# A change to a kernel

A Trainium2 kernel in raw Bass. Each change is traced through the code before it is run; then its result is given, and at the end why.

## The inputs

From the reference program:

~~~python
kernel_name = 'mk_cond_seq_d4_seqx_r8_1e5165'
~~~

The reference program's inputs, by name, type and shape:

~~~text
x: float32 [2, 512, 144]
cond_1152: float32 [2, 144]
L0_cond_w_adaln: float32 [144, 864]
L0_cond_b_adaln: float32 [864]
L0_cond_w_qkv: float32 [144, 432]
L0_cond_b_qkv: float32 [432]
L0_cond_w_proj: float32 [144, 144]
L0_cond_b_proj: float32 [144]
L0_cond_w_gate: float32 [144, 4]
L0_cond_w1: float32 [4, 144, 576]
L0_cond_b1: float32 [4, 576]
L0_cond_w2: float32 [4, 576, 144]
L0_cond_b2: float32 [4, 144]
L1_cond_w_mod: float32 [144, 864]
L1_cond_b_mod: float32 [864]
L1_cond_w_qkv: float32 [144, 432]
L1_cond_b_qkv: float32 [432]
L1_cond_g_q: float32 [9]
L1_cond_g_k: float32 [9]
L1_cond_w_proj: float32 [144, 144]
L1_cond_b_proj: float32 [144]
L1_cond_w1: float32 [144, 576]
L1_cond_b1: float32 [576]
L1_cond_w2: float32 [576, 144]
L1_cond_b2: float32 [144]
L2_cond_W_qkv: float32 [144, 432]
L2_cond_b_qkv: float32 [432]
L2_cond_W_proj: float32 [144, 144]
L2_cond_b_proj: float32 [144]
L2_cond_W_fc1: float32 [144, 576]
L2_cond_b_fc1: float32 [576]
L2_cond_W_fc2: float32 [576, 144]
L2_cond_b_fc2: float32 [144]
L2_cond_W_ada: float32 [144, 864]
L2_cond_b_ada: float32 [864]
L3_cond_P: float32 [144, 64]
L3_cond_W: float32 [2016, 144]
L3_cond_b: float32 [2016]
~~~

## The kernel

This version passes the check below. Parts that the changes do not touch are left out, as marked.

~~~python
from contextlib import ExitStack
import concourse.bass as bass
from concourse import mybir
F32 = mybir.dt.float32
F32R = mybir.dt.float32r
I32 = mybir.dt.int32
ALU = mybir.AluOpType
ACT = mybir.ActivationFunctionType
AX = mybir.AxisListType
RMAX = bass.bass_isa.ReduceOp.max
P = 128
B, N, C = 2, 512, 144
NH, HD = 16, 9
T = N // P
CR = C - P
LAYERS, EXPERTS, TOP_K = 3, 4, 2
FF = 4 * C
FT = FF // P
# ... lines 19 to 21 left out
GRP = 4
G = NH // GRP
# ... lines 24 to 26 left out
VW = HD + 1
BLOCKS = LAYERS * B
STEPS = T * NH
GSTEPS = T * GRP
# ... lines 31 to 38 left out
S = 64
NSKEW = S * (S - 1) // 2
VP = 126
VT = NSKEW // VP
# ... lines 43 to 47 left out
def mlps_of(block):
    layer, b = divmod(block, B)
    return range(EXPERTS * b, EXPERTS * b + EXPERTS) if layer == 0 else [EXPERTS * B + block - B]
def mlp_item(m):
    return 1 + m if m < 2 else m + 2 if m <= EXPERTS * B else m + 3
LAYER_ITEM = [0, 3, EXPERTS * B + 3]
# ... lines 54 to 60 stand in the diff
        out += [("mods", 1, 1)]
    if block == 2:
        out += [("mods", 2, 0), ("prep", LAYER_ITEM[2])]
    if block == 3:
        out += [("mods", 2, 1)]
    if 1 <= block < BLOCKS - 1:
        out += [("norm", block + 1, "msa"), ("qkv", block + 1)]
    if block == BLOCKS - 1:
        out += [("norm", block - 1, "x"), ("rotate", 0)]
    return out
def after_attention(block):
    out = [("norm", block, "o"), ("proj", block), ("norm", block, "mlp")]
    if block // B == 0:
        out.append(("gate", block))
# ... lines 75 to 107 stand in the diff
def max_tiles(step):
    at = sum(MAX_SHARE[:step % GSTEPS])
    return [divmod(i, GRP) for i in range(at, at + MAX_SHARE[step % GSTEPS])]
class Banks:
    def __init__(self, banks, drained):
        self.banks, self.drained, self.n = banks, drained, 0
    def take(self):
        before, i = divmod(self.n, len(self.banks))
        self.n += 1
        return self.banks[i], self.drained[i], before
def idle(ring, stage):
    for n in BANKS_OF[stage]:
        for _ in range(n):
            ring.take()
        yield
class Tally:
    def __init__(self):
        self.n = {}
    def next(self, name):
        self.n[name] = self.n.get(name, 0) + 1
        return self.n[name]
def build(nc, a, out):
    with ExitStack() as ctx:
        def sb(name, shape, dt=F32):
            return ctx.enter_context(nc.sbuf_tensor(name, shape, dt))
        def bank(name):
            return ctx.enter_context(nc.psum_tensor(name, [P, 512], F32))
        def sem(name):
            return ctx.enter_context(nc.semaphore(name))
# ... lines 137 to 165 left out
        qk_gain = sb("qk_gain", [P, 2, HD])
        qk_sq = sb("qk_sq", [P, 2 * NH, HD])
        qk_mean = sb("qk_mean", [P, 2 * NH])
        qk_var = sb("qk_var", [P, 2 * NH])
        qk_rstd = sb("qk_rstd", [P, 2 * NH])
        qs_tok = sb("qs_tok", [P, NH, 32], F32R)
        ks_tok = sb("ks_tok", [P, NH, 32], F32R)
# ... lines 173 to 179 stand in the diff
        o_tok = sb("o_tok", [P, 2, T, C])
        gated = sb("gated", [P, 2, C])
        logits = sb("logits", [P, T, EXPERTS])
# ... lines 183 to 188 left out
        e_row = moe[:, 0:B, :]
        y_out = moe[:, :, :].rearrange("p (n t) c -> p n t c", n=2)
        g_raw = sb("g_raw", [P, 2, N])
# ... lines 192 to 197 stand in the diff
        v_row = sb("v_row", [B * VT, VP])
        p_nat = sb("p_nat", [P, S])
        p_nat_d = sb("p_nat_d", [CR, S])
# ... lines 201 to 232 left out
        gain_in = sem("gain_in")
# ... lines 234 to 298 left out
        block = ctx.enter_context(nc.Block())
        @block.sync
        def _(sp):
            def load_item(i):
                if i == 0:
                    sp.wait_ge(s["zeroed"], 1)
                else:
                    sp.wait_ge(s["weights_ready"], i)
                for dst, src in item_dmas[i]:
                    sp.dma_start(dst, src).then_inc(item_in, 16)
            def load_ada(l):
                if l:
                    sp.wait_ge(s["mods_part"], 4 * l)
                w, b = [("L0_cond_w_adaln", "L0_cond_b_adaln"), ("L1_cond_w_mod", "L1_cond_b_mod"),
                        ("L2_cond_W_ada", "L2_cond_b_ada")][l]
                sp.dma_start(ada_a[:, :], a[w][0:P, :]).then_inc(ada_in, 16)
                sp.dma_start(ada_d[0:CR, :], a[w][P:C, :]).then_inc(ada_in, 16)
                sp.dma_start(ada_d[CR:CR + 1, :], a[b].rearrange("(o n) -> o n", o=1)).then_inc(ada_in, 16)
            def load_w(i):
                if i >= 2:
                    sp.wait_ge(s["v_summed"], WCH * (i - 1))
                sp.dma_start(w_rows[:, i % 2, :, :],
                             a["L3_cond_W"].rearrange("(t p) c -> p t c", p=VP)[:, WCH * i:WCH * (i + 1), :])\
                    .then_inc(w_in[i % 2], 16)
# ... lines 323 to 329 left out
            load_ada(0)
            for b in range(B):
# ... lines 332 to 352 stand in the diff
            flat = v_scratch.rearrange("(b t) p -> b (t p)", b=B)
            off = 0
# ... lines 355 to 363 left out
            for n in range(2 * B):
                b, pair = divmod(n, 2)
                sp.wait_ge(s["y_ready"], n + 1)
                sp.dma_start(out[b].rearrange("(t p) c -> p t c", p=P)[:, 2 * pair:2 * pair + 2, :],
                             y_out[:, n % 2, :, :]).then_inc(y_stored[n % 2], 16)
            for i in range(2):
                sp.wait_ge(y_stored[i], 32)
        @block.gpsimd
        def _(pool):
            ring, mring, seen = ring_d(), ring_m(), Tally()
            done = [0]
            def link(ins):
                done[0] += 1
                ins.then_inc(s["pool_done"], 1)
                pool.wait_ge(s["pool_done"], done[0])
# ... lines 379 to 391 left out
            link(pool.affine_select(out=lower[:, :, :], in_=lower[:, :, :], compare_op=ALU.is_gt, fill=0.0, base=0,
                                    pattern=[[1, EXPERTS], [-1, EXPERTS]], channel_multiplier=0))
# ... lines 394 to 400 stand in the diff
            done[0] += SQUARINGS
            pool.memset(skew[:, :, :], 0.0).then_inc(s["consts_ready"], 1)
            def prep(i):
# ... lines 404 to 430 left out
            def norm(blk, kind):
                b, l = blk % B, blk // B
                mv = mod[:, b, l % 2, :, :]
                first = 0 if kind == "msa" else 3
                if kind == "o":
                    pool.wait_ge(s["o_taken"], G * (blk + 1))
                    if seen.n.get("norm", 0):
                        pool.wait_ge(s["h_turned"], T * seen.n["norm"])
                seen.next("norm")
                for t in range(T):
                    if kind != "o":
                        pool.wait_ge(s["xn_ready"], seen.next("xn_ready"))
                    tile = h_tok[:, t, 0:C]
                    d2 = h_tok[:, t, P + 32:P + DW].rearrange("p (r w) -> p r w", r=2)[:, :, 0:CR]
                    src = h_tok[:, t, P:C]
# ... lines 446 to 456 left out
            def qkv(blk):
                for slot in range(2 + T):
                    ring.take(), ring.take()
                    if 1 <= slot <= T:
                        t = slot - 1
                        heads = lambda at: qkv_tok[:, t, at:at + C].rearrange("p (h d) -> p h d", d=HD)
                        pool.wait_ge(s["hi_ready"], 3 * seen.next("hi_ready"))
# ... lines 464 to 468 left out
            def mlp(m, blk):
# ... lines 470 to 475 left out
            def solver(step):
                if step[0] in SOLVER_BANK:
                    mring.take()
                if step[0] == "scale":
                    pool.wait_ge(s["norm_in"], 1)
                    pool.partition_all_reduce(rs_norm[:, 1, :], rs_norm[:, 0, :], S, RMAX).then_inc(s["norm_out"], 1)
            walk = {"norm": norm, "qkv": qkv, "mlp": mlp}
            def side(todo):
                for st in todo:
                    if st[0] == "prep":
                        prep(*st[1:])
                    else:
                        yield from walk[st[0]](*st[1:]) if st[0] in walk else idle(ring, st[0])
            for _ in side(HEAD):
# ... lines 490 to 496 stand in the diff
            for _ in side(TAIL):
                pass
        @block.scalar
        def _(act):
            ring, mring, seen = ring_d(), ring_m(), Tally()
# ... lines 502 to 505 left out
            def exps(n):
                if n >= PROBS and n % GRP == 0:
                    act.wait_ge(s["pv_done"], (n - PROBS) // GRP + 1)
# ... lines 509 to 511 left out
            def o_copy(grp):
                act.wait_ge(s["pv_done"], T * (grp + 1))
                act.activation(o_t[:, :], o_bank[:, :], ACT.Copy).then_inc(s["o_copied"], 1)
            def norm(blk, kind):
# ... lines 516 to 518 left out
                act.wait_ge(s["h_turned"], T * seen.next("norm"))
                act.activation(h_hi[:, :], a_bank[:, :], ACT.Copy).then_inc(s["h_hi_ready"], 1)
                act.activation(h_d[:, :], d_bank[0:DW, :], ACT.Copy).then_inc(s["h_hi_ready"], 1)
                yield
            def qkv(blk):
                copied = []
                for slot in range(2 + T):
                    taken = ring.take(), ring.take()
                    if slot < 2:
                        copied += [(drained, before + 1) for _, drained, before in taken]
                        for i, (bk, drained, _) in enumerate(taken):
                            act.wait_ge(s["qkv_full"], seen.next("qkv_full"))
                            act.activation(qkv_tok[:, 2 * slot + i, :], bk[:, 0:3 * C], ACT.Copy).then_inc(drained, 1)
# ... lines 532 to 539 stand in the diff
                        tile = qkv_tok[:, t, :]
                        heads = lambda at: tile[:, at:at + C].rearrange("p (h d) -> p h d", d=HD)
                        places = lambda to: to[:, :, 0:3 * HD].rearrange("p h (w d) -> p h w d", w=3)
                        if blk // B == 1:
                            act.wait_ge(s["qk_normed"], seen.next("qk_normed"))
                        else:
                            act.wait_ge(*copied[t])
                        if seen.n.get("stack_turned", 0):
                            act.wait_ge(s["stack_turned"], 2 * seen.n.get("stack", 0))
                        seen.next("stack")
                        act.activation(v_aug[:, blk % 2, t, 0:NH * VW].rearrange("p (h w) -> p h w", w=VW)[:, :, 0:HD],
                                       heads(2 * C), ACT.Copy).then_inc(s["hi_ready"], 1)
# ... lines 552 to 556 left out
            def gate(blk):
                ring.take()
                yield
                act.wait_ge(s["gate_shifted"], seen.next("gate_shifted"))
                act.activation(cw[:, :, :], logits[:, :, :], ACT.Exp).then_inc(s["gate_exp"], 1)
                yield
            def mlp(m, blk):
                for f in range(FT + 1):
                    bk, drained, _ = ring.take()
                    n = seen.next("up_full")
                    act.wait_ge(s["up_full"], n)
                    if n > 2:
                        act.wait_ge(s["g_lo_ready"], n - 2)
# ... lines 570 to 579 stand in the diff
                    full = seen.next("solver_full")
                if step[0] == "v_rows":
                    act.wait_ge(drained, before + 1)
                    act.dma_start(v_scratch, v_row[:, :]).then_inc(scratch_in, 16)
                elif step[0] == "p_load":
                    act.wait_ge(s["solver_full"], full)
                    act.activation(q_rows[:, :], bk[0:S, 0:C], ACT.Copy).then_inc(drained, 1)
            walk = {"norm": norm, "qkv": qkv, "gate": gate, "mlp": mlp}
# ... lines 588 to 603 stand in the diff
                if n < BLOCKS * STEPS:
                    exps(n)
                if n // GSTEPS + 1 < BLOCKS * G:
# ... lines 607 to 614 left out
        def _(dve):
            ring, mring, seen = ring_d(), ring_m(), Tally()
            done = [0]
            def link(ins):
# ... lines 619 to 624 stand in the diff
                    link(dve.scalar_tensor_tensor(out=t, in0=v, scalar=-0.5, in1=y, op0=ALU.mult, op1=ALU.mult))
                    link(dve.tensor_tensor(t, t, y, ALU.mult))
                    link(dve.scalar_tensor_tensor(out=y, in0=t, scalar=1.5, in1=y, op0=ALU.add, op1=ALU.mult))
# ... lines 628 to 639 left out
            def take_max(grp, t, j):
                bk, drained, _ = mring.take()
                dve.wait_ge(s["max_full"], seen.next("max_full"))
                dve.tensor_reduce(row_max[:, grp % 2, t, MAXROW + 32 * j:MAXROW + 32 * j + 1], bk[:, :], AX.X, ALU.max).then_inc(drained, 1)
            def place_max(grp):
                bk, drained, before = mring.take()
                q = q_t[:, grp // G % 2, grp % G, :]
                dve.wait_ge(s["max_turned"], grp + 1)
                dve.scalar_tensor_tensor(out=q, in0=bk[:, :], scalar=-1.0, in1=q.bitcast(F32), op0=ALU.mult,
                                         op1=ALU.add).then_inc(drained, 1)
                dve.wait_ge(drained, before + 1)
            def o_normalise(grp):
                dve.wait_ge(s["o_turned"], grp + 1)
# ... lines 653 to 658 left out
            def mods(l, b):
                for half in range(2):
                    bk, drained, before = ring.take()
                    dve.wait_ge(s["mods_full"], seen.next("mods_full"))
                    src = bk[:, 0:3 * C].rearrange("p (v c) -> p v c", v=3)
                    dst = mod[:, b, l % 2, 3 * half:3 * half + 3, :]
                    dve.tensor_copy(dst[:, 0:3:2, :], src[:, 0:3:2, :]).then_inc(s["mods_part"], 1)
                    dve.tensor_scalar(dst[:, 1, :], src[:, 1, :], 1.0, None, ALU.add).then_inc(drained, 1)
                    dve.wait_ge(drained, before + 1)
                    dve.wait_ge(s["mods_part"], seen.next("mods_part"))
                yield
            def norm(blk, kind):
                b = blk % B
                if kind != "o":
                    if kind == "msa" and blk < B:
                        dve.wait_ge(x_in[b], 16)
                    if kind != "x":
# ... lines 676 to 681 stand in the diff
                        done[0] += T
                        dve.wait_ge(s["dve_done"], done[0])
                        link(dve.tensor_scalar(nwt[:, 1, 0:T], mean_var[:, :, 1], EPS, None, ALU.add))
                        rsqrt(rstd[:, :], nwt[:, 1, 0:T], nwt[:, 0, 0:T])
                    if seen.n.get("norm", 0):
                        dve.wait_ge(s["h_turned"], T * seen.n["norm"])
# ... lines 688 to 696 left out
                        ins.then_inc(s["xn_ready"], 1)
                seen.next("norm")
# ... lines 699 to 707 stand in the diff
            def qkv(blk):
                l, copied = blk // B, []
                for slot in range(2 + T):
                    taken = ring.take(), ring.take()
                    if slot < 2:
                        copied += [(drained, before + 1) for _, drained, before in taken]
                    if slot < T and l == 1:
                        t = slot
                        if blk == B and t == 0:
                            dve.wait_ge(gain_in, 32)
# ... lines 718 to 724 stand in the diff
                        link(dve.tensor_reduce(qk_var[:, :], qk_sq[:, :, :], AX.X, ALU.add))
                        link(dve.tensor_scalar(qk_var[:, :], qk_var[:, :], 1.0 / HD, EPS, ALU.mult, ALU.add))
                        rsqrt(qk_rstd[:, :], qk_var[:, :], nwt[:, 0, :])
                        link(dve.tensor_tensor(qk, qk, wide(qk_rstd[:, :]), ALU.mult))
                        g4 = qkv_tok[:, t, 0:2 * C].rearrange("p (w h d) -> p w h d", w=2, d=HD)
# ... lines 730 to 741 stand in the diff
                gv = mod[:, b, l % 2, vector, :].unsqueeze(1).to_broadcast([P, 2, C])
                dve.tensor_tensor(gated[:, :, :], bk[:, 0:2 * C].rearrange("p (t c) -> p t c", t=2), gv, ALU.mult)\
                    .then_inc(drained, 1)
                dve.wait_ge(drained, before + 1)
                xs = x_tok[:, b * T + t0:b * T + t0 + 2, :]
                link(dve.tensor_tensor(xs, xs, gated[:, :, :], ALU.add))
            def proj(blk):
                for pair in range(2):
                    bk, drained, before = ring.take()
                    dve.wait_ge(s["proj_full"], seen.next("proj_full"))
                    residual(bk, drained, before, blk, 2 * pair, 2)
                yield
            def gate(blk):
                bk, drained, before = ring.take()
                dve.wait_ge(s["gate_full"], seen.next("gate_full"))
                dve.tensor_copy(logits[:, :, :], bk[:, 0:T * EXPERTS].rearrange("p (t e) -> p t e", t=T))\
                    .then_inc(drained, 1)
                dve.wait_ge(drained, before + 1)
# ... lines 760 to 775 left out
                dve.wait_ge(s["gate_exp"], seen.next("gate_exp"))
# ... lines 777 to 782 left out
            def mlp(m, blk):
                for f in range(FT + 1):
                    _, drained, before = ring.take()
                    n = seen.next("g_raw_ready")
                    dve.wait_ge(drained, before + 1)
                    if f < FT:
                        dve.tensor_tensor(g_lo[:, f, :], g_raw[:, (n - 1) % 2, :], g_hi[:, f, :].bitcast(F32),
                                          ALU.subtract).then_inc(s["g_lo_ready"], 1)
                    else:
# ... lines 792 to 800 stand in the diff
                        for i in range(2):
                            t = 2 * pair + i
                            src, w = bk[:, i * C:(i + 1) * C], cw[:, t, e:e + 1]
# ... lines 804 to 811 left out
                        dve.wait_ge(drained, before + 1)
                    else:
                        residual(bk, drained, before, blk, 2 * pair, 5)
                    if blk // B == 0 and e == EXPERTS - 1 and pair == 1:
                        b, l = blk % B, blk // B
                        gv = mod[:, b, l % 2, 5, :].unsqueeze(1).to_broadcast([P, T, C])
# ... lines 818 to 824 stand in the diff
                    bk, drained, before = ring.take()
                    dve.wait_ge(s["proj_full"], seen.next("proj_full"))
                    dve.tensor_copy(gated[:, :, :], bk[:, 0:2 * C].rearrange("p (t c) -> p t c", t=2))\
                        .then_inc(drained, 1)
                    dve.wait_ge(drained, before + 1)
# ... lines 830 to 832 left out
                    dve.tensor_tensor(y_out[:, n % 2, :, :], gated[:, :, :], x_tok[:, t0:t0 + 2, :], ALU.add)\
                        .then_inc(s["y_ready"], 1)
                    dve.wait_ge(s["y_ready"], n + 1)
# ... lines 836 to 845 stand in the diff
                    dve.wait_ge(drained, before + 1)
                if kind == "v":
                    t = step[1]
# ... lines 849 to 858 left out
                elif kind == "v_rows":
                    dve.wait_ge(s["solver_full"], full)
                    dve.wait_ge(p_in, 64)
                    dve.tensor_tensor(v_row[:, :], bk[0:B * VT, 0:VP], vb_row[:, :], ALU.add).then_inc(drained, 1)
                elif kind == "mgs":
# ... lines 864 to 867 left out
                    dve.tensor_tensor_reduce(out=bc_sq[:, :], in0=bc_row[:, :], in1=bc_row[:, :], scale=1.0, scalar=0.0,
                                             op0=ALU.mult, op1=ALU.add, accum_out=s_small[:, 3:4])\
                        .then_inc(s["dve_done"], 1)
                    dve.tensor_tensor_reduce(out=bc_scr[0:S, :], in0=q_rows[:, :], in1=bc_row[:, :], scale=1.0,
# ... lines 872 to 878 stand in the diff
                                           ALU.mult, ALU.mult))
                    drain(dve.scalar_tensor_tensor(out=q_rows[:, :], in0=bc_row[:, :], scalar=s_small[:, 2:3],
                                                   in1=q_rows[:, :], op0=ALU.mult, op1=ALU.add))
# ... lines 882 to 888 left out
                elif kind == "lu":
                    j = step[1]
                    dve.wait_ge(s["solver_full"], full)
                    w = bk[0:S, j:j + 1]
                    link(dve.tensor_scalar(s_sign[:, j:j + 1], w, 0.0, 2.0, ALU.is_ge, ALU.mult))
# ... lines 894 to 900 stand in the diff
                                           ALU.mult, ALU.mult))
                    drain(dve.scalar_tensor_tensor(out=lu[:, :], in0=bk[0:S, 0:S], scalar=s_small[:, 2:3],
                                                   in1=lu[:, :], op0=ALU.mult, op1=ALU.add))
# ... lines 904 to 919 left out
                elif kind == "scale":
# ... lines 921 to 933 left out
                    dve.scalar_tensor_tensor(out=rot[:, :, 0, :], in0=skew_b[:, :, :], scalar=-1.0 / TAYLOR,
                                             in1=eyes, op0=ALU.mult, op1=ALU.add).then_inc(s["rot_ready"], 1)
# ... lines 936 to 967 left out
            walk = {"mods": mods, "norm": norm, "qkv": qkv, "proj": proj, "gate": gate, "mlp": mlp,
                    "rotate": rotate}
# ... lines 970 to 980 stand in the diff
                grp = n // GSTEPS
                if n % GSTEPS == 5 and grp > 0:
                    o_normalise(grp - 1)
                maxima = list(max_tiles(n)) if grp + 1 < BLOCKS * G else []
# ... lines 985 to 996 stand in the diff
                    place_max(grp + 1)
            o_normalise(BLOCKS * G - 1)
            for _ in side(TAIL):
                pass
        @block.tensor
        def _(pe):
            ring, mring, seen = ring_d(), ring_m(), Tally()
# ... lines 1004 to 1006 left out
            def take(r):
                bk, drained, before = r.take()
                if before:
                    pe.wait_ge(drained, before)
                return bk, (drained, before + 1)
# ... lines 1012 to 1020 left out
            def scores(n):
                grp, kt, j = n // GSTEPS, n % GSTEPS // GRP, n % GRP
                par, g = grp // G % 2, grp % G
                rows = slice(32 * j, 32 * j + 32)
                if n % GSTEPS == 0:
                    pe.wait_ge(*placed[grp])
# ... lines 1027 to 1030 left out
            def max_scores(grp, t, j):
                par, g = grp // G % 2, grp % G
                rows = slice(32 * j, 32 * j + 32)
                if grp % G == 0 and t == 0 and j == 0:
                    for w in stacks[grp // G]:
                        pe.wait_ge(*w)
                bk, _ = take(mring)
                pe.matmul(bk[:, :], q_t[rows, par, g, t * P:(t + 1) * P], k_t[rows, par, g, :],
                          start=True, stop=True).then_inc(s["max_full"], 1)
            def max_turn(grp):
                for i in range(M_BANKS):
# ... lines 1042 to 1048 stand in the diff
                par, g = grp // G % 2, grp % G
                pe.wait_ge(s["probs_ready"], GRP * (quad + 1))
                if kt == 0 and grp > 0:
                    pe.wait_ge(s["o_taken"], grp)
                for j in range(GRP):
                    at = (g * GRP + j) * VW
# ... lines 1055 to 1058 left out
            def o_turn(grp):
                pe.wait_ge(s["o_copied"], grp + 1)
# ... lines 1061 to 1063 left out
            def mods(l, b):
# ... lines 1065 to 1073 left out
            def norm(blk, kind):
# ... lines 1075 to 1079 left out
                for t in range(T):
# ... lines 1081 to 1084 left out
                    pe.transpose(d_bank[0:DW, cols], h_tok[:, t, P:P + DW], ident[:, :]).then_inc(s["h_turned"], 1)
# ... lines 1086 to 1092 left out
            def qkv(blk):
                l = blk // B
                stacks[blk] = []
                for slot in range(2 + T):
# ... lines 1097 to 1104 left out
                    else:
                        (qb, q_done), (kb, k_done) = take(ring), take(ring)
                        seen.next("stack_ready")
# ... lines 1108 to 1116 stand in the diff
            def pair_linear(bk, pair, parts, signal):
                for i in range(2):
                    ins = linear(bk[:, i * C:(i + 1) * C], h_tile(2 * pair + i), *parts)
                ins.then_inc(signal, 1)
            def proj(blk):
# ... lines 1122 to 1129 left out
            def gate(blk):
# ... lines 1131 to 1139 left out
            def mlp(m, blk):
                i = m % 2
                for f in range(FT + 1):
# ... lines 1143 to 1146 left out
                    c = slice(f * P, (f + 1) * P)
                    pe.matmul(bk[:, :], ff_hi[:, i, c], h_hi[:, :], start=True, stop=False)
                    pe.matmul(bk[:, :], ff_hi[:, i, c], h_lo[:, :], start=False, stop=False)
# ... lines 1150 to 1173 stand in the diff
                    h_wait()
                    pe.wait_ge(*m_ready[b])
# ... lines 1176 to 1188 stand in the diff
                                       ident[0:VP, 0:VP])
                elif kind == "p_load":
                    pe.wait_ge(p_in, 64)
                    pe.transpose(bk[0:S, 0:P], p_nat[:, :], ident[:, :])
                    ins = pe.transpose(bk[0:S, P:C], p_nat_d[:, :], ident[0:CR, 0:CR])
                elif kind in ("mgs", "lu"):
                    j = step[1]
                    src = q_rows[:, :] if kind == "mgs" else lu[:, :]
                    if kind == "lu" and j == 0:
                        pe.wait_ge(s["col_done"], 1)
                    else:
                        pe.wait_ge(*last[chain])
# ... lines 1201 to 1206 left out
                elif kind == "taylor":
                    if step[1] == TAYLOR - 1:
                        pe.wait_ge(s["rot_ready"], 1)
                    else:
                        pe.wait_ge(*last[chain])
# ... lines 1212 to 1214 left out
                elif kind == "turned":
                    pe.wait_ge(*last[chain])
                    for b in range(B):
                        ins = pe.transpose(bk[0:S, b * S:(b + 1) * S], rot[:, b, 0, :], ident[0:S, 0:S])
                elif kind == "square":
                    pe.wait_ge(*last[chain])
                    for b in range(B):
                        for r in range(2):
                            at = (2 * b + r) * S
# ... lines 1224 to 1230 left out
                elif kind == "m":
                    b = step[1]
                    if b == 0:
                        pe.wait_ge(*last[chain])
# ... lines 1235 to 1238 left out
                last[chain] = ready
            walk = {"mods": mods, "norm": norm, "qkv": qkv, "proj": proj, "gate": gate, "mlp": mlp,
                    "rotate": rotate}
# ... lines 1242 to 1252 stand in the diff
                grp = n // GSTEPS
                scores(n)
# ... lines 1255 to 1270 stand in the diff
                pass
def kernel(**inputs):
# ... lines 1273 to 1285 left out
~~~

## The check

Each version is built for the chip and then run in the instruction-level simulator with its race detector on. The run must end, and the outputs must be finite and agree with the reference within bounds. A version can fail by a data race, a semaphore race, a deadlock, NaN or inf, wrong values, a read of memory that it has not written, or a refusal by the build. The simulator fills memory that was never written with NaN and refuses most reads of bytes that still belong to an earlier tile.

## Change 1, to the kernel above

~~~diff
--- before.py
+++ after.py
@@ -54,7 +54,7 @@
 def stages(block):
     out = []
     if block == 0:
-        out += [("mods", 0, 1), ("norm", 1, "msa"), ("qkv", 1), ("prep", 1), ("prep", 2), ("mods", 1, 0), ("prep", 3)]
+        out += [("norm", 1, "msa"), ("qkv", 1), ("prep", 1), ("prep", 2), ("mods", 1, 0), ("prep", 3)]
     if block >= 1:
         out += after_attention(block - 1)
     if block == 1:
@@ -75,33 +75,49 @@
     for m in mlps_of(block):
         out.append(("mlp", m, block))
     return out
-HEAD = [("mods", 0, 0), ("prep", 0), ("norm", 0, "msa"), ("qkv", 0)]
+HEAD = [("mods", 0, 0), ("mods", 0, 1), ("prep", 0), ("norm", 0, "msa"), ("qkv", 0)]
 TAIL = after_attention(BLOCKS - 1) + [("norm", BLOCKS - 1, "x"), ("rotate", 1)]
 WOVEN = [st for block in range(BLOCKS) for st in stages(block)]
 BANKS_OF = {"prep": (), "mods": (2,), "norm": (0, 2, 0), "qkv": (2, 2, 2, 2, 2, 2), "proj": (2,), "gate": (1, 0),
-            "mlp": (5, 1, 1), "rotate": (2,)}
-def due(n):
-    block, step = divmod(n, STEPS)
-    total = sum(len(BANKS_OF[s[0]]) for s in stages(block))
-    first, last = (0 if block == 0 else 4), (STEPS if block == BLOCKS - 1 else STEPS - GSTEPS - 2)
-    upto = lambda u: total * max(0, min(u - first, last - first)) // (last - first)
-    return upto(step + 1) - upto(step)
-QR_CHAIN = [("v", t) for t in range(VT)] + [("v_rows",), ("p_load",)]
-QR_CHAIN += [("mgs", j) for j in range(S)] + [("unit_cols",)]
+            "mlp": (7, 0), "rotate": (2,)}
+ROOM = {"prep": (), "mods": (1,), "norm": (4, 1, 2), "qkv": (2, 2, 2, 2, 2, 2), "proj": (2,), "gate": (2, 1),
+        "mlp": (1, 1), "rotate": (1,)}
+def slot_steps():
+    steps = [0] * (BLOCKS * STEPS)
+    for block in range(BLOCKS):
+        first, last = (0 if block == 0 else 4), (STEPS if block == BLOCKS - 1 else STEPS - GSTEPS - 2)
+        room = [w for st in stages(block) for w in ROOM[st[0]]]
+        for i in range(len(room)):
+            steps[block * STEPS + first + sum(room[:i]) * (last - first) // sum(room)] += 1
+    return steps
+SLOTS = slot_steps()
+V_CHAIN = [("v", t) for t in range(VT)] + [("v_rows",)]
+QR_CHAIN = [("p_load",)] + [("mgs", j) for j in range(S)] + [("unit_cols",)]
 QR_CHAIN += [("lu", j) for j in range(S)] + [("signs",), ("less_one",), ("y",), ("m", 0), ("m", 1)]
 EXP_CHAIN = [("skew",), ("scale",)] + [("taylor", n) for n in range(TAYLOR - 1, 0, -1)] + [("turned",)]
 EXP_CHAIN += [("square", i) for i in range(SQUARINGS)]
+HEAD_FROM = 3
+HEAD_SLOTS = sum(len(BANKS_OF[st[0]]) for st in HEAD)
+EARLY = HEAD_SLOTS - HEAD_FROM + T * GRP // 2
+QR_PACE = 5
 EXP_FROM = 141
 def solver_plan():
     plan = [[] for _ in range(BLOCKS * STEPS)]
-    for i, part in enumerate(QR_CHAIN):
-        plan[2 * i].append(part)
+    for i, part in enumerate(V_CHAIN):
+        plan[2 * i + 1].append(part)
+    for i, part in enumerate(QR_CHAIN[EARLY:]):
+        plan[i * QR_PACE // 2].append(part)
     for i, part in enumerate(EXP_CHAIN):
         plan[EXP_FROM + 4 * i].append(part)
     last = {part: n for n, parts in enumerate(plan) for part in parts}
     assert last[EXP_CHAIN[-1]] < last[("less_one",)] and last[QR_CHAIN[-1]] < BLOCKS * STEPS - GSTEPS
     return plan
 SOLVER_PLAN = solver_plan()
+def head_parts(slot):
+    return QR_CHAIN[slot - HEAD_FROM:slot - HEAD_FROM + 1] if slot >= HEAD_FROM else []
+def first_parts(i):
+    at = HEAD_SLOTS - HEAD_FROM + i // 2
+    return QR_CHAIN[at:at + 1] if i % 2 else []
 SOLVER_BANK = ("v_rows", "p_load", "mgs", "lu", "skew", "taylor", "turned", "square", "y", "m")
 MAX_SHARE = [2, 2] + [1] * (GSTEPS - 4) + [0, 0]
 TURN_AT = GSTEPS - 2
@@ -173,7 +189,7 @@
         q_t = sb("q_t", [P, 2, G, N], F32R)
         k_t = sb("k_t", [P, 2, G, N], F32R)
         v_aug = sb("v_aug", [P, 2, T, NH * VW + 32])
-        row_max = sb("row_max", [P, 2, T, P])
+        row_max = sb("row_max", [P, 2, T, P], F32R)
         probs = sb("probs", [P, PROBS, N])
         o_t = sb("o_t", [P, N])
         o_rden = sb("o_rden", [P, T, GRP])
@@ -192,6 +208,7 @@
         g_hi = sb("g_hi", [P, FT + 1, N], F32R)
         g_lo = sb("g_lo", [P, FT, N], F32R)
         ident = sb("ident", [P, P])
+        ident_r = sb("ident_r", [P, P], F32R)
         w_rows = sb("w_rows", [VP, 2, WCH, C])
         v_col = sb("v_col", [VP, B, VT])
         vb_row = sb("vb_row", [B * VT, VP])
@@ -332,21 +349,21 @@
                 sp.dma_start(x_tok[:, b * T:(b + 1) * T, :], a["x"][b].rearrange("(t p) c -> p t c", p=P))\
                     .then_inc(x_in[b], 16)
             load_item(0)
-            for i, g in enumerate(("L1_cond_g_q", "L1_cond_g_k")):
-                sp.dma_start(qk_gain[:, i, :], a[g].rearrange("(o n) -> o n", o=1).to_broadcast([P, HD]))\
-                    .then_inc(gain_in, 16)
-            load_item(1)
-            load_w(0)
-            load_w(1)
             for b in range(B):
                 sp.dma_start(vb_row[b * VT:(b + 1) * VT, :], a["L3_cond_b"].rearrange("(t p) -> t p", p=VP))\
                     .then_inc(p_in, 16)
             sp.dma_start(p_nat[:, :], a["L3_cond_P"][0:P, :]).then_inc(p_in, 16)
             sp.dma_start(p_nat_d[:, :], a["L3_cond_P"][P:C, :]).then_inc(p_in, 16)
+            for i, g in enumerate(("L1_cond_g_q", "L1_cond_g_k")):
+                sp.dma_start(qk_gain[:, i, :], a[g].rearrange("(o n) -> o n", o=1).to_broadcast([P, HD]))\
+                    .then_inc(gain_in, 16)
+            load_w(0)
+            load_w(1)
+            load_ada(1)
+            load_item(1)
             for i in range(2, VT // WCH):
                 load_w(i)
             load_item(2)
-            load_ada(1)
             load_item(3)
             sp.wait_ge(scratch_in, 16)
             sp.wait_ge(s["consts_ready"], 1)
@@ -394,7 +411,8 @@
             link(pool.memset(neg_after[:, :], -1.0))
             link(pool.affine_select(out=neg_after[:, :], in_=neg_after[:, :], compare_op=ALU.is_gt, fill=0.0, base=0,
                                     pattern=[[-1, S]], channel_multiplier=1))
-            link(pool.memset(row_max[:, :, :, :], 0.0))
+            link(pool.tensor_copy(ident_r[:, :], ident[:, :]))
+            link(pool.memset(row_max[:, :, :, :].bitcast(F32), 0.0))
             link(pool.memset(u_d[:, :], 0.0))
             for i in range(SQUARINGS):
                 pool.memset(pow2[:, i:i + 1], float(2 ** i)).then_inc(s["pool_done"], 1)
@@ -490,7 +508,7 @@
                 pass
             woven = side(WOVEN)
             for n in range(BLOCKS * STEPS):
-                for _ in range(due(n)):
+                for _ in range(SLOTS[n]):
                     next(woven)
                 for part in SOLVER_PLAN[n]:
                     solver(part)
@@ -532,8 +550,11 @@
                     else:
                         bk, drained, _ = taken[0]
                         act.wait_ge(s["stack_turned"], seen.next("stack_turned"))
-                        seen.next("stack_turned")
                         act.activation(q_t[:, blk % 2, :, (slot - 2) * P:(slot - 1) * P],
+                                       bk[:, :].rearrange("p (g n) -> p g n", g=G), ACT.Copy).then_inc(drained, 1)
+                        bk, drained, _ = taken[1]
+                        act.wait_ge(s["stack_turned"], seen.next("stack_turned"))
+                        act.activation(k_t[:, blk % 2, :, (slot - 2) * P:(slot - 1) * P],
                                        bk[:, :].rearrange("p (g n) -> p g n", g=G), ACT.Copy).then_inc(drained, 1)
                     if 1 <= slot <= T:
                         t = slot - 1
@@ -570,10 +591,9 @@
                     act.activation(g_raw[:, (n - 1) % 2, :], bk[:, :], ACT.Gelu_apprx_tanh)\
                         .then_inc(s["g_raw_ready"], 1)
                     act.activation(g_hi[:, f, :], bk[:, :], ACT.Gelu_apprx_tanh).then_inc(drained, 1)
-                yield
-                for pair in range(2):
-                    ring.take()
-                    yield
+                ring.take(), ring.take()
+                yield
+                yield
             def solver(step):
                 if step[0] in SOLVER_BANK:
                     bk, drained, before = mring.take()
@@ -588,16 +608,20 @@
             def side(todo):
                 for st in todo:
                     yield from walk[st[0]](*st[1:]) if st[0] in walk else idle(ring, st[0])
-            for _ in side(HEAD):
-                pass
-            for _ in range(T * GRP + 1):
+            for slot, _ in enumerate(side(HEAD)):
+                for part in head_parts(slot):
+                    solver(part)
+            for i in range(T * GRP):
                 mring.take()
+                for part in first_parts(i):
+                    solver(part)
+            mring.take()
             woven = side(WOVEN)
             for n in range(BLOCKS * STEPS + 1):
                 if n % GSTEPS == 3 and n > GSTEPS:
                     o_copy(n // GSTEPS - 1)
                 if n:
-                    for _ in range(due(n - 1)):
+                    for _ in range(SLOTS[n - 1]):
                         next(woven)
                     for part in SOLVER_PLAN[n - 1]:
                         solver(part)
@@ -619,6 +643,7 @@
                 done[0] += 1
                 ins.then_inc(s["dve_done"], 1)
                 dve.wait_ge(s["dve_done"], done[0])
+            fill = [lambda: None]
             def rsqrt(y, v, t):
                 link(dve.tensor_scalar(y.bitcast(I32), v.bitcast(I32), -0.5, 1597463007.0, ALU.mult, ALU.add))
                 for _ in range(3):
@@ -676,6 +701,7 @@
                         for i in range(T):
                             dve.bn_stats(stat[:, i, :], x_tok[:, b * T + i, :]).then_inc(s["dve_done"], 1)
                         done[0] += T
+                        fill[0]()
                         dve.wait_ge(s["dve_done"], done[0])
                         for i in range(T):
                             dve.bn_aggr(mean_var[:, i, :], stat[:, i, :]).then_inc(s["dve_done"], 1)
@@ -699,9 +725,11 @@
                 yield
                 (a_bank, a_free, _), (d_bank, d_free, _) = ring.take(), ring.take()
                 yield
-                dve.wait_ge(s["h_hi_ready"], 2 * seen.n["norm"])
+                fill[0]()
+                dve.wait_ge(s["h_hi_ready"], 2 * seen.n["norm"] - 1)
                 dve.tensor_tensor(h_lo[:, :], a_bank[:, :], h_hi[:, :].bitcast(F32), ALU.subtract)\
                     .then_inc(a_free, 1)
+                dve.wait_ge(s["h_hi_ready"], 2 * seen.n["norm"])
                 dve.tensor_tensor(h_d[32:64, :], d_bank[32:64, :], h_d[32:64, :].bitcast(F32), ALU.subtract)\
                     .then_inc(d_free, 1)
                 yield
@@ -718,7 +746,10 @@
                         dve.wait_ge(*copied[t])
                         qk = qkv_tok[:, t, 0:2 * C].rearrange("p (h d) -> p h d", d=HD)
                         wide = lambda v: v.unsqueeze(2).to_broadcast([P, 2 * NH, HD])
-                        link(dve.tensor_reduce(qk_mean[:, :], qk, AX.X, ALU.add))
+                        dve.tensor_reduce(qk_mean[:, :], qk, AX.X, ALU.add).then_inc(s["dve_done"], 1)
+                        done[0] += 1
+                        fill[0]()
+                        dve.wait_ge(s["dve_done"], done[0])
                         link(dve.tensor_scalar(qk_mean[:, :], qk_mean[:, :], 1.0 / HD, None, ALU.mult))
                         link(dve.tensor_tensor(qk, qk, wide(qk_mean[:, :]), ALU.subtract))
                         link(dve.tensor_tensor(qk_sq[:, :, :], qk, qk, ALU.mult))
@@ -730,12 +761,6 @@
                         dve.tensor_tensor(g4, g4, qk_gain[:, :, :].unsqueeze(2).to_broadcast([P, 2, NH, HD]),
                                           ALU.mult).then_inc(s["qk_normed"], 1)
                         dve.wait_ge(s["qk_normed"], seen.next("qk_normed"))
-                    if slot >= 2:
-                        bk, drained, _ = taken[1]
-                        seen.next("stack_turned")
-                        dve.wait_ge(s["stack_turned"], seen.next("stack_turned"))
-                        dve.tensor_copy(k_t[:, blk % 2, :, (slot - 2) * P:(slot - 1) * P],
-                                        bk[:, :].rearrange("p (g n) -> p g n", g=G)).then_inc(drained, 1)
                     yield
             def residual(bk, drained, before, blk, t0, vector):
                 b, l = blk % B, blk // B
@@ -792,9 +817,9 @@
                         dve.tensor_tensor(g_hi[FR:P, f, :], g_raw[FR:P, (n - 1) % 2, :],
                                           g_hi[FR:P, f, :].bitcast(F32), ALU.subtract)\
                             .then_inc(s["g_lo_ready"], 1)
-                yield
-                for pair in range(2):
-                    bk, drained, before = ring.take()
+                down = ring.take(), ring.take()
+                yield
+                for pair, (bk, drained, before) in enumerate(down):
                     dve.wait_ge(s["down_full"], seen.next("down_full"))
                     if blk // B == 0:
                         e = m % EXPERTS
@@ -818,7 +843,7 @@
                         link(dve.tensor_tensor(moe[:, :, :], moe[:, :, :], gv, ALU.mult))
                         xs = x_tok[:, b * T:(b + 1) * T, :]
                         link(dve.tensor_tensor(xs, xs, moe[:, :, :], ALU.add))
-                    yield
+                yield
             def rotate(b):
                 for pair in range(2):
                     n = 2 * b + pair
@@ -836,10 +861,10 @@
                 yield
             eye = ident[0:S, 0:S]
             eyes = eye.unsqueeze(1).to_broadcast([S, B, S])
-            def solver(step, meanwhile):
+            def solver(step, taken):
                 kind = step[0]
-                if kind in SOLVER_BANK:
-                    bk, drained, before = mring.take()
+                if taken:
+                    bk, drained, before = taken
                     full = seen.next("solver_full")
                 def drain(ins):
                     ins.then_inc(drained, 1)
@@ -872,7 +897,7 @@
                                              scalar=0.0, op0=ALU.mult, op1=ALU.add, accum_out=s_small[:, 0:1])\
                         .then_inc(s["dve_done"], 1)
                     done[0] += 2
-                    meanwhile()
+                    fill[0]()
                     dve.wait_ge(s["dve_done"], done[0])
                     link(dve.reciprocal(s_small[:, 1:2], s_small[:, 3:4]))
                     link(dve.tensor_scalar(s_small[:, 2:3], s_small[:, 0:1], s_small[:, 1:2], neg_after[:, j:j + 1],
@@ -894,7 +919,7 @@
                     dve.scalar_tensor_tensor(out=s_small[:, 0:1], in0=s_sign[:, j:j + 1], scalar=-1.0, in1=w,
                                              op0=ALU.add, op1=ALU.add).then_inc(s["dve_done"], 1)
                     done[0] += 1
-                    meanwhile()
+                    fill[0]()
                     dve.wait_ge(s["dve_done"], done[0])
                     link(dve.reciprocal(s_small[:, 1:2], s_small[:, 0:1]))
                     link(dve.tensor_scalar(s_small[:, 2:3], lu[:, j:j + 1], s_small[:, 1:2], neg_after[:, j:j + 1],
@@ -970,11 +995,15 @@
             def side(todo):
                 for st in todo:
                     yield from walk[st[0]](*st[1:]) if st[0] in walk else idle(ring, st[0])
-            for _ in side(HEAD):
-                pass
-            for t in range(T):
-                for j in range(GRP):
-                    take_max(0, t, j)
+            def solve(part):
+                solver(part, mring.take() if part[0] in SOLVER_BANK else None)
+            for slot, _ in enumerate(side(HEAD)):
+                for part in head_parts(slot):
+                    solve(part)
+            for i in range(T * GRP):
+                take_max(0, *divmod(i, GRP))
+                for part in first_parts(i):
+                    solve(part)
             place_max(0)
             woven = side(WOVEN)
             for n in range(BLOCKS * STEPS + 1):
@@ -985,12 +1014,17 @@
                 def next_max():
                     if maxima:
                         take_max(grp + 1, *maxima.pop(0))
+                def fill_once():
+                    if len(maxima) == len(max_tiles(n)):
+                        next_max()
                 if n:
-                    for _ in range(due(n - 1)):
+                    taken = [mring.take() if part[0] in SOLVER_BANK else None for part in SOLVER_PLAN[n - 1]]
+                    fill[0] = fill_once
+                    for part, banks in zip(SOLVER_PLAN[n - 1], taken):
+                        solver(part, banks)
+                    for _ in range(SLOTS[n - 1]):
                         next(woven)
-                    for i, part in enumerate(SOLVER_PLAN[n - 1]):
-                        alone = i + 1 == len(SOLVER_PLAN[n - 1]) and len(maxima) == len(max_tiles(n))
-                        solver(part, next_max if alone else lambda: None)
+                    fill[0] = lambda: None
                 while maxima:
                     next_max()
                 if n % GSTEPS == TURN_AT and grp + 1 < BLOCKS * G:
@@ -1042,7 +1076,8 @@
                     pe.wait_ge(m_drained[i], (mring.n + M_BANKS - 1 - i) // M_BANKS)
                 bk, placed[grp] = take(mring)
                 for t in range(T):
-                    ins = pe.transpose(bk[:, t * P:(t + 1) * P], row_max[:, grp % 2, t, :], ident[:, :])
+                    ins = pe.matmul(bk[:, t * P:(t + 1) * P], row_max[:, grp % 2, t, :], ident_r[:, :],
+                                    start=True, stop=True)
                 ins.then_inc(s["max_turned"], 1)
             def pv(quad):
                 grp, kt = quad // T, quad % T
@@ -1108,9 +1143,9 @@
                         pe.wait_ge(s["stack_ready"], seen.next("stack_ready"))
                         for bk, src in ((qb, qs_tok), (kb, ks_tok)):
                             for g in range(G):
-                                ins = pe.transpose(bk[:, g * P:(g + 1) * P],
-                                                   src[:, g * GRP:(g + 1) * GRP, :].rearrange("p h w -> p (h w)")
-                                                   .bitcast(F32), ident[:, :])
+                                ins = pe.matmul(bk[:, g * P:(g + 1) * P],
+                                                src[:, g * GRP:(g + 1) * GRP, :].rearrange("p h w -> p (h w)"),
+                                                ident_r[:, :], start=True, stop=True)
                             ins.then_inc(s["stack_turned"], 1)
                         stacks[blk] += [q_done, k_done]
                     yield
@@ -1150,24 +1185,27 @@
                     pe.matmul(bk[:, :], ff_lo[:, i, c], h_hi[:, :], start=False, stop=False)
                     pe.matmul(bk[:, :], ff_d[:, i, c], h_d[:, :], start=False, stop=True)\
                         .then_inc(s["up_full"], 1)
-                yield
                 for pair in range(2):
                     bk, _ = take(ring)
-                    pe.wait_ge(s["g_lo_ready"], (FT + 1) * (m + 1))
                     for k in range(2):
                         t = 2 * pair + k
                         dst, cols = bk[:, k * C:(k + 1) * C], slice(t * P, (t + 1) * P)
                         for f in range(FT):
+                            if t == 0:
+                                pe.wait_ge(s["g_lo_ready"], (FT + 1) * m + f + 1)
                             w = slice(W2_AT + f * C, W2_AT + (f + 1) * C)
                             pe.matmul(dst, g_hi[:, f, cols], ff_hi[:, i, w], start=(f == 0), stop=False)
                             pe.matmul(dst, g_lo[:, f, cols], ff_hi[:, i, w], start=False, stop=False)
                             pe.matmul(dst, g_hi[:, f, cols], ff_lo[:, i, w], start=False, stop=False)
+                        if t == 0:
+                            pe.wait_ge(s["g_lo_ready"], (FT + 1) * (m + 1))
                         w = slice(W2T_AT, NM)
                         pe.matmul(dst, g_hi[:, FT, cols], ff_hi[:, i, w], start=False, stop=False)
                         pe.matmul(dst, g_hi[0:FR, FT, cols], ff_lo[0:FR, i, w], start=False, stop=False)
                         ins = pe.matmul(dst, ones_r[:, :], ff_d[:, i, N1:NMD], start=False, stop=True)
                     ins.then_inc(s["down_full"], 1)
-                    yield
+                yield
+                yield
             def rotate(b):
                 for pair in range(2):
                     bk, _ = take(ring)
@@ -1176,13 +1214,13 @@
                     pair_linear(bk, pair, (m_hi[:, b, :], m_lo[:, b, :], m_d[:, b, :]), s["proj_full"])
                 yield
             m_ready = {}
-            last = [None, None]
+            last = [None] * 3
             def solver(step):
                 kind = step[0]
                 if kind not in SOLVER_BANK:
                     return
                 bk, ready = take(mring)
-                chain = 0 if step in QR_CHAIN else 1
+                chain = 0 if step in QR_CHAIN else 1 if step in EXP_CHAIN else 2
                 if kind == "v_rows":
                     pe.wait_ge(s["v_summed"], VT)
                     ins = pe.transpose(bk[0:B * VT, 0:VP], v_col[:, :, :].rearrange("p b t -> p (b t)"),
@@ -1242,11 +1280,13 @@
             def side(todo):
                 for st in todo:
                     yield from walk[st[0]](*st[1:]) if st[0] in walk else idle(ring, st[0])
-            for _ in side(HEAD):
-                pass
-            for t in range(T):
-                for j in range(GRP):
-                    max_scores(0, t, j)
+            for slot, _ in enumerate(side(HEAD)):
+                for part in head_parts(slot):
+                    solver(part)
+            for i in range(T * GRP):
+                max_scores(0, *divmod(i, GRP))
+                for part in first_parts(i):
+                    solver(part)
             max_turn(0)
             woven = side(WOVEN)
             for n in range(BLOCKS * STEPS):
@@ -1255,16 +1295,16 @@
                 if grp + 1 < BLOCKS * G:
                     for t, j in max_tiles(n):
                         max_scores(grp + 1, t, j)
-                    if n % GSTEPS == TURN_AT:
-                        max_turn(grp + 1)
                 if n % GSTEPS == 4 and grp > 0:
                     o_turn(grp - 1)
                 if n % GRP == 2 and n > GRP:
                     pv(n // GRP - 1)
-                for _ in range(due(n)):
-                    next(woven)
+                if n % GSTEPS == TURN_AT and grp + 1 < BLOCKS * G:
+                    max_turn(grp + 1)
                 for part in SOLVER_PLAN[n]:
                     solver(part)
+                for _ in range(SLOTS[n]):
+                    next(woven)
             pv(T * BLOCKS * G - 1)
             o_turn(BLOCKS * G - 1)
             for _ in side(TAIL):
~~~

### Trace

**Step 1. Inventory, in diff order.**
- `stages(0)` loses `("mods", 0, 1)`, and HEAD gains it.
- `BANKS_OF["mlp"]` becomes (7, 0). `due` is replaced by `ROOM` and `SLOTS`.
- The solver chain splits into V_CHAIN and QR_CHAIN, with part of QR run during HEAD. `plan[i * QR_PACE // 2]` sets the parts from `EARLY` on.
- `row_max` becomes F32R, `ident_r` [P, P] is new, and the SP loads are reordered.
- Pool copies `ident_r` and memsets `row_max` through a bitcast.
- ACT takes over the `k_t` copies, mlp yields twice, and head parts are woven in.
- DVE gets `fill`, called in norm, qkv, mgs and lu. The `h_hi_ready` wait is split, banks are taken up front, and the solver now runs before the woven slots.
- PE uses matmuls with `ident_r` instead of transposes. Its mlp issues the down products in the first slot, and its solver runs before the woven slots.

**Step 2. Matmul in place of transpose.** `pe.matmul(bk[...], row_max[...], ident_r, start=True, stop=True)` gives lhsT.T @ I, which is the transpose. Both operands are F32R in SBUF and the output is 128 fp32 columns of one bank. Each of the four outputs is its own complete group in disjoint columns. A second start clears only written-bits, not data, as the Trainium skill's PSUM page states, so nothing is lost. Could a NaN in an unwritten column now spread? `row_max` is memset over its full extent. The whole 128-row result was already contracted against `k_t`, so an unwritten element would already have spoiled scores.

**Step 3. Who writes `ident_r` first?** `link(pool.tensor_copy(ident_r...))` makes Pool wait for its own completion before later setup and before its qkv work. PE reads it after `stack_ready`, whose increments stand in unprinted lines. The printed lines show no gap.

**Step 4. `k_t` copies on ACT.** PE increments `stack_turned` twice per slot, q first and then k. ACT waits `seen.next` for q, then `seen.next` for k, so the values are 1, 2, 3, 4. DVE's block and its wait both go. `if seen.n.get("stack_turned", 0): wait 2 * stack` still compares with totals of two per stack. `drained` is incremented once per bank. Counts agree.

**Step 5. Split `h_hi_ready`.** ACT increments once after `h_hi` and once after `h_d`, on one strict FIFO. For norm 1, value 1 covers `h_hi` and value 2 covers `h_d`. During the first subtraction DVE reads `a_bank` while ACT may read `d_bank`, which are different banks. Closed.

**Step 6. Ring order for `mring`.** PE at step n takes maxima(n), the turn, then solver(n). DVE at iteration n takes the banks of solver(n-1) into `taken`, then maxima(n), then `place_max`. The sequences match even when `fill` runs early.

**Step 7. Plan numbers.** STEPS = 64 and GSTEPS = 16. HEAD_SLOTS = 1+1+0+3+6 = 11, so EARLY = 11-3+8 = 16. QR_CHAIN has 1+64+1+64+5 = 135 parts. The remaining 119 sit at 0, 2, 5, 7, ..., 295, that is at steps congruent to 0 or 2 mod 5. The end, 295, is below 368.

**Step 8. What must PE finish before the maximum that `fill` waits for?** DVE iteration n runs solver(n-1). In mgs, `fill[0]()` calls `take_max`, which waits `max_full` for a tile of step n. PE issues that tile in step n, after `for _ in range(SLOTS[n-1]): next(woven)` of step n-1. DVE runs its own woven slots of n-1 only after the solver parts. If PE's slot needs DVE's same slot, a cycle forms. Does any slot do so?

**Step 9. The mlp slot.** Before its first yield PE now executes `pe.wait_ge(s["g_lo_ready"], (FT + 1) * m + f + 1)`. Those increments come from DVE's mlp first slot, `dve.tensor_tensor(g_lo[...]).then_inc(s["g_lo_ready"], 1)`. So PE's first mlp slot cannot end until DVE runs the same slot. It remains to find a step that holds this slot, an mgs or lu part, and a pending maximum.

**Step 10. Slots of block 1.** `stages(1)` is norm o 7, proj 2, norm mlp 7, gate 3, four mlp of 2 each, mods 1, norm 7, qkv 12, which sums to 47. The span is 4 to 46, so 42. The mlp first slots have cumulative room 19, 21, 23 and 25:
- 19·42//47 = 16, step 84, 84 mod 5 = 4: no QR part.
- 21·42//47 = 18, step 86, mod 1: none.
- 23·42//47 = 20, step 88, mod 3: none.
- 25·42//47 = 22, step 90, mod 0: i = 36 and 36·5//2 = 90.

The part at step 90 is QR_CHAIN[16+36] = QR_CHAIN[52] = ("mgs", 51). The mlp is m = 3.

**Step 11. Pending maximum.** At n = 91, 91 % 16 = 11 and MAX_SHARE[11] = 1. grp = 5, and 6 < 24, so `maxima` has one entry. `len(maxima) == len(max_tiles(n))` is 1 == 1, so `fill_once` takes it. The mgs part is alone in the step and nothing filled before it.

**Step 12. Run it.**
- PE step 90 issues the mgs product, then enters mlp 3. It reaches at the latest `wait_ge(g_lo_ready, 16)`, where 15 have been posted by m = 0 to 2.
- DVE iteration 91 takes `solver_full`, issues the two reductions, enters `fill[0]()` and waits for the `max_full` count of step 91's tile.
- PE would issue that tile only after mlp 3.
- DVE would post the 16th `g_lo_ready` only after the mgs part.

ACT cannot help, since it never increments `g_lo_ready` or `max_full`. The bank counts of the rings do not matter. The old order let DVE run its woven slots first, and PE's up slot did not contain the `g_lo_ready` wait.

**Step 13. Remaining places.**
- The gate's second slot and the first mlp slot share step 80+4 = 84 (18·42//47 = 16), which holds no fill.
- Steps such as 165 hold an lu part and an EXP part. Whether that also blocks depends on M_BANKS, whose definition is left out.
- Pool's mlp body is left out.

**Step 14. Weighing.** The cycle at step 90 rests on queue order and semaphore counts alone, so it holds on every schedule. No earlier printed access shows a race or a build refusal. The forecast is that PE and DVE stop against each other in block 1.

Verdict before the run: it deadlocks (chance of passing: 4 in 100).

### Result

The version deadlocked.

~~~text
DeadlockException: Deadlock detected!
simulate(): machine quiescent with 31 timeline(s) still parked — deadlock:
  core 0 I-1466: parked on SemWait { wait: SyncWait { sync_type: semaphore, id: 150, ant_name: Some("g_lo_ready"), wait_mode: sem_ge_imm, wait_value: Some(16), wait_reg: None }, receive_overhead_ns: 8 }
  core 0 I-288: parked on SemWait { wait: SyncWait { sync_type: semaphore, id: 124, ant_name: Some("mods_part"), wait_mode: sem_ge_imm, wait_value: Some(8), wait_reg: None }, receive_overhead_ns: 0 }
  core 0 I-3809: parked on SemWait { wait: SyncWait { sync_type: semaphore, id: 141, ant_name: Some("max_full"), wait_mode: sem_ge_imm, wait_value: Some(110), wait_reg: None }, receive_overhead_ns: 7 }
  core 0 I-651: parked on SemWait { wait: SyncWait { sync_type: semaphore, id: 126, ant_name: Some("xn_ready"), wait_mode: sem_ge_imm, wait_value: Some(13), wait_reg: None }, receive_overhead_ns: 35 }
[cut]
~~~

## Trying a fix

Steps 9 to 12 hold: I-1466 is PE's `g_lo_ready` 16 in mlp 3, I-3809 DVE's fill for tile 16+80+13+1 = 110. PE's down products belong one slot later. Step 13's doubled steps, such as 165, likely block too; only the last part may fill.

~~~diff
--- before.py
+++ after.py
@@ -1020,7 +1020,8 @@
                 if n:
                     taken = [mring.take() if part[0] in SOLVER_BANK else None for part in SOLVER_PLAN[n - 1]]
+                    for i, (part, banks) in enumerate(zip(SOLVER_PLAN[n - 1], taken)):
+                        fill[0] = fill_once if i + 1 == len(taken) else lambda: None
+                        solver(part, banks)
                     fill[0] = fill_once
-                    for part, banks in zip(SOLVER_PLAN[n - 1], taken):
-                        solver(part, banks)
                     for _ in range(SLOTS[n - 1]):
                         next(woven)
@@ -1186,4 +1187,5 @@
                     pe.matmul(bk[:, :], ff_d[:, i, c], h_d[:, :], start=False, stop=True)\
                         .then_inc(s["up_full"], 1)
+                yield
                 for pair in range(2):
                     bk, _ = take(ring)
@@ -1205,5 +1207,4 @@
                         ins = pe.matmul(dst, ones_r[:, :], ff_d[:, i, N1:NMD], start=False, stop=True)
                     ins.then_inc(s["down_full"], 1)
-                yield
                 yield
             def rotate(b):
~~~

The down products now wait for a DVE slot of an earlier step; in blocks 1 and 2 the two slots of one mlp never share a step. Bank order is unchanged, since slots run in sequence. The guard keeps a maximum from needing an undrained solver bank. Left-out waits and later stages, never reached by the failed run, could still hide another deadlock or a race, but the printed counts agree. Chance of passing: 80 in 100.

The patched version deadlocked.

~~~text
DeadlockException: Deadlock detected!
simulate(): machine quiescent with 35 timeline(s) still parked — deadlock:
  core 0 I-1466: parked on SemWait { wait: SyncWait { sync_type: semaphore, id: 150, ant_name: Some("g_lo_ready"), wait_mode: sem_ge_imm, wait_value: Some(16), wait_reg: None }, receive_overhead_ns: 8 }
  core 0 I-1467: parked on DeviceAcquire { device: Engine { engine: Activation, component: WAIT_STAGE }, role: OTHER, parts: DeviceParts { mask: 65535, mode: 0 } }
  core 0 I-1469: parked on DeviceAcquire { device: Engine { engine: Activation, component: WAIT_STAGE }, role: OTHER, parts: DeviceParts { mask: 65535, mode: 0 } }
  core 0 I-288: parked on SemWait { wait: SyncWait { sync_type: semaphore, id: 124, ant_name: Some("mods_part"), wait_mode: sem_ge_imm, wait_value: Some(8), wait_reg: None }, receive_overhead_ns: 0 }
[cut]
~~~

### A second try, on top of the first

The first try named the wrong instruction. I-1466 with `g_lo_ready` 16 is still parked, and I-1467 and I-1469 queue behind it on Activation: it is ACT's `n - 2` wait for n = 18, the third product of mlp 3. The list is cut; PE likely needs that bank again for its fifth product, in a ring that is likely of two banks. So the up products alone close the cycle at step 90: DVE's fill awaits a maximum of step 91 before its own mlp slot can post 16. Moving the down products could not help, so that move is taken back. The fault is DVE's solver, with its fill, placed before the woven slots. A repair must keep the fill out of steps that hold an mlp slot; restoring the old order would drop more of the change.

~~~diff
--- before.py
+++ after.py
@@ -92,4 +92,9 @@
     return steps
 SLOTS = slot_steps()
+def mlp_steps():
+    names = [st[0] for block in range(BLOCKS) for st in stages(block) for _ in ROOM[st[0]]]
+    at = [n for n in range(BLOCKS * STEPS) for _ in range(SLOTS[n])]
+    return {n for n, name in zip(at, names) if name == "mlp"}
+MLP_STEPS = mlp_steps()
 V_CHAIN = [("v", t) for t in range(VT)] + [("v_rows",)]
 QR_CHAIN = [("p_load",)] + [("mgs", j) for j in range(S)] + [("unit_cols",)]
@@ -1016,5 +1021,5 @@
                         take_max(grp + 1, *maxima.pop(0))
                 def fill_once():
-                    if len(maxima) == len(max_tiles(n)):
+                    if n - 1 not in MLP_STEPS and len(maxima) == len(max_tiles(n)):
                         next_max()
                 if n:
@@ -1187,5 +1192,4 @@
                     pe.matmul(bk[:, :], ff_d[:, i, c], h_d[:, :], start=False, stop=True)\
                         .then_inc(s["up_full"], 1)
-                yield
                 for pair in range(2):
                     bk, _ = take(ring)
@@ -1207,4 +1211,5 @@
                         ins = pe.matmul(dst, ones_r[:, :], ff_d[:, i, N1:NMD], start=False, stop=True)
                     ins.then_inc(s["down_full"], 1)
+                yield
                 yield
             def rotate(b):
~~~

At iteration 91 DVE now finishes the mgs part and its mlp slot without asking for a maximum, so ACT gets 16 and PE can go on, down products included. The maxima are still taken afterwards in the same bank order. The other slots take at most two banks and rest on slots of earlier steps. The guard for doubled steps stays. What remains is a fault in left-out lines or past block 1, which neither run reached. Chance of passing: 83 in 100.

The patched version passed the check.

The run confirms that keeping the fill out of mlp steps ends the cycle. The patched version was not run on a chip. The patch cures the fault. In block 2 it also covers steps 150 and 152, where lu parts meet first mlp slots. It gives up fills in second mlp slots too, such as step 85, more than needed. The two-bank ring and the danger at step 165 were guesses at left-out lines. No run tested the guard for doubled steps alone.

## Why change 1 failed

The deciding rule comes from the code: a queue that fills a wait with another queue's later work also waits for everything in front of that work, and an increment still behind the fill cannot serve any of it. Here the scalar queue stands between the two. Its gelu of an up product waits for the vector queue's subtraction two products earlier, and the tensor queue gets its banks back through the second gelu of that product. Neither cut list shows a wait of the tensor queue, so the place where it stopped is inferred.

The first try's run shows that the down products are not needed for the cycle. With them one slot later the same scalar wait stays parked. Their own wait for the first `g_lo_ready` of the mlp would close the cycle as well, if the tensor queue reached it.

Before the change the vector queue ran `next(woven)` ahead of `solver`, so its mlp slot was posted before any fill.

A chip would hang too. The Trainium skill's TensorE page has matmuls start in program order and VectorE strict FIFO.

The trace in hindsight. The forecast was right. Steps 8 to 12 decided it: step 90, ("mgs", 51), mlp 3 and the pending maximum all recount. Step 12 put the tensor queue "at the latest" at its own wait for 16. The parked wait for 16 was the scalar queue's, which step 12 mentions only as no help, and the first try read it as the tensor queue's.

Step 13's doubt about a step with an lu and an EXP part, such as 165, stays open: the patched version guards such steps, so its pass does not tell whether they would block. Step 3 leaned on the left-out `stack_ready` increments, and the left-out Pool mlp body was not judged. The patched version raised nothing on either.

To carry over. When a wait is filled with work that itself needs later work of another queue, list every wait that queue meets before that later work, those reached through a third queue included, and check that none needs an increment still behind the fill. Recheck this when slots are merged or reordered.
